# A change to a kernel

A Trainium2 kernel in raw Bass. Each change is traced through the code before it is run; then its result is given, and at the end why.

## The inputs

From the reference program:

~~~python
kernel_name = 'mk_decoder_postln_d1_seqx_r8_f05ee3'
~~~

The reference program's inputs, by name, type and shape:

~~~text
x: float32 [8, 128, 256]
ctx_2048: float32 [8, 128, 256]
L0_attn_ln_g: float32 [256]
L0_attn_ln_b: float32 [256]
L0_attn_Wq: float32 [256, 256]
L0_attn_bq: float32 [256]
L0_attn_Wk: float32 [256, 256]
L0_attn_bk: float32 [256]
L0_attn_Wv: float32 [256, 256]
L0_attn_bv: float32 [256]
L0_attn_Wo: float32 [256, 256]
L0_attn_bo: float32 [256]
L0_xattn_ssm_kernel: float32 [16, 256]
L0_xattn_D: float32 [16]
L0_ffn_W_q: float32 [256, 128]
L0_ffn_keys: float32 [2, 64, 64]
L0_ffn_down_embed: float32 [512, 256]
L0_ffn_up_embed: float32 [512, 256]
L0_ffn_gate_w: float32 [256, 1024]
L0_ffn_up_w: float32 [256, 1024]
L0_ffn_down_w: float32 [1024, 256]
~~~

## The kernel

This version passes the check below. Parts that the changes do not touch are left out, as marked.

~~~python
import concourse.bass as bass
from concourse import mybir
from contextlib import ExitStack
import numpy as np
def decoder_layer(nc, x, ctx_in, wq, wk, wv, wo, taps, w_query, keys, down_embed, up_embed, gate_w, up_w, down_w,
                  cols, rows, out):
    fp32 = mybir.dt.float32
    bf16 = mybir.dt.bfloat16
    i32 = mybir.dt.int32
    u32 = mybir.dt.uint32
    ALU = mybir.AluOpType
    ACT = mybir.ActivationFunctionType
    AX = mybir.AxisListType
    P = 128
    B, S, D = x.shape
    KC = D // P
    H = 16
    DH = D // H
    HD = S // H
    HALF = H // KC
    RG = 4
    EPS = 1e-5
    MASKED = -1e30
    ND = HD // 2 + 1
    WR = ND - 2
    YW = HD + WR
    KW = HD + ND - 1
    NPR = ND * HD
    F = gate_w.shape[1]
    FM = F // P
    NE = down_embed.shape[0]
    EC = NE // P
    NK = keys.shape[2]
    TK = 8
    NT = B
    G = 2
    TG = NT // G
    LOWEST = -3.0e38
    WARM = 12
    TG4 = H // 4
    es = ExitStack()
    with es:
        def sb(name, shape, dt=fp32):
            return es.enter_context(nc.sbuf_tensor(name, shape, dt))
        def sem(name):
            return es.enter_context(nc.semaphore(name))
        def over(ap, at, shape, dt=fp32):
            step = [1]
            for m in reversed(shape[2:]):
                step.insert(0, step[0] * m)
            v = bass.AP(ap.tensor, ap.offset + at, [list(ap.ap[0])] + [[a, m] for a, m in zip(step, shape[1:])])
            assert at + step[0] * shape[1] <= int(np.prod(ap.shape[1:]))
            return v if dt == fp32 else v.bitcast(dt)
        x_sb = sb("x_sb", [P, B, D])
        xb_sb = sb("xb_sb", [P, B, D])
        c_sb = sb("c_sb", [P, B, D])
        w_sb = {n: sb(f"w_{n}", [P, KC, D]) for n in ("q", "k", "v", "o")}
# ... lines 58 to 61 left out
        toep = sb("toep", [P, H, D])
        wqr_sb = sb("wqr_sb", [P, KC, P])
        key_sb = sb("key_sb", [P, 2, NK])
        gate_sb = sb("gate_sb", [P, KC, F])
        up_sb = sb("up_sb", [P, KC, F])
        down_sb = sb("down_sb", [P, FM, D])
        de_sb = sb("de_sb", [P, EC, D])
        deT = sb("deT", [P, KC, NE])
        ue_sb = sb("ue_sb", [P, EC, D])
        ident = sb("ident", [P, P])
        anti = sb("anti", [P, P])
# ... lines 73 to 77 left out
        power = sb("power", [P, B])
        iota_i = sb("iota_i", [P, NK], i32)
        iota_f = sb("iota_f", [P, NK])
        stat1 = sb("stat1", [P, B, 6])
        mv1 = sb("mv1", [P, B, 2])
        var1 = sb("var1", [P, B])
        rstd1 = sb("rstd1", [P, B])
        xh = sb("xh", [P, 2, D])
        xnT = sb("xnT", [P, 2, KC, P])
        qT = sb("qT", [P, 2, KC, 2, P])
        kT = sb("kT", [P, 2, KC, P])
        qT_bf = sb("qT_bf", [P, KC, 2, P], bf16)
        kT_bf = sb("kT_bf", [P, KC, P], bf16)
        vext = sb("vext", [P, 2, H, DH + 1])
        negmax = sb("negmax", [P, RG, KC, 2], bf16)
        shift = sb("shift", [P, RG, KC * 2, P], bf16)
        shift32 = shift[:, :, :, :].rearrange("p r h q -> p (r h q)").bitcast(fp32)
        pT = sb("pT", [P, RG, KC, 2, P])
        rsum = sb("rsum", [P, H])
        av = sb("av", [P, D])
        avT = sb("avT", [P, KC, P])
        res = sb("res", [P, D])
        stat2 = sb("stat2", [P, 6])
        mv2 = sb("mv2", [P, 2])
        var2 = sb("var2", [P, 1])
        rstd2 = sb("rstd2", [P, 1])
        x1 = sb("x1", [P, B, D])
        kk = sb("kk", [P, KC, H, B, KW])
        kv = sb("kv", [P, 2, KC, 2, B, ND, HD])
        Y = sb("Y", [P, KC, H, B, ND, YW])
        QW = WR + HD + ND - 1
        qq = over(toep[:, :, :], 0, [P, 2, KC, H, QW])
        z = [over(pT[:, :, :, :, :], 0, [P, KC, TK, H, HD]),
             over(kv[:, :, :, :, :, :, :], 0, [P, KC, TK, H, HD])]
        res2 = over(shift32, 0, [P, 2, D])
        stat3 = sb("stat3", [P, 6])
        mv3 = sb("mv3", [P, 2])
        var3 = sb("var3", [P, 1])
        rstd3 = sb("rstd3", [P, 1])
        x2 = xb_sb
        x2T = over(c_sb[:, :, :], 0, [P, KC, B, P])
        qm_home = x_sb[:, :, :]
        qm = over(qm_home, 0, [P, 2 * B * P])
        rt = over(kk[:, :, :, :, :], 0, [P, NT, 2, NK])
# ... lines 122 to 126 left out
        m8 = sb("m8", [P, NT, TK])
        pair_r = over(kk[:, :, :, :, :], 1536, [P, NT, TK, TK])
        sel = over(kk[:, :, :, :, :], 2048, [P, NT, TK, TK])
        ew = over(Y[:, :, :, :, :, :], 8192, [P, NT, TK, TK])
        tmp = over(kk[:, :, :, :, :], 2560, [P, NT, TK, TK])
        zs = sb("zs", [P, NT])
        rz = sb("rz", [P, NT])
        p511 = sb("p511", [P, NT])
        cnt = sb("cnt", [P, NT, TK])
        cx = sb("cx", [P, NT, TK])
        rk = over(qm_home, 0, [P, 2, TK, NK])
        rank = over(Y[:, :, :, :, :, :], 8704, [P, NT, NK])
        ex = sb("ex", [P, NT, TK])
        ey = over(Y[:, :, :, :, :, :], 9216, [P, NT, NK])
        hT = Y[:, :, :, :, :, :].rearrange("p a b c d e -> p (a b c d e)")[:, 0:FM * B * P].rearrange(
            "p (m t) -> p m t", m=FM)
        pd = toep[:, :, :].rearrange("p h l -> p (h l)").rearrange("p (t a b) -> p t a b", t=NT, a=TK)
        gs = over(Y[:, :, :, :, :, :], 9728, [P, 2, 512])
        es_t = over(Y[:, :, :, :, :, :], 10752, [P, 2, NE])
        cT = over(Y[:, :, :, :, :, :], 11776, [P, 2, EC, P])
        res4 = over(Y[:, :, :, :, :, :], 12800, [P, 2, D])
        stat4 = sb("stat4", [P, 6])
        mv4 = sb("mv4", [P, 2])
        var4 = sb("var4", [P, 1])
        rstd4 = sb("rstd4", [P, 1])
        y_out = over(Y[:, :, :, :, :, :], 13312, [P, 2, D])
        ps = es.enter_context(nc.psum_tensor("ps", [P, 8, 512], fp32))
        sc_ps = ps[:, 0:RG, :]
        xT_ps = ps[:, 4, 0:D].rearrange("p (c t) -> p c t", c=KC)
# ... lines 156 to 161 left out
        CW = B * NPR
        conv_ps = ps[:, 7, 0:CW]
        names = """qkb_r crev_r l_x0 l_x1 l_cols l_rows l_toep0 l_toep1 l_toep2 l_toep3 l_ctx l_wq l_wk l_wv l_wo l_wqr l_key l_gate
        l_up l_down l_de l_ue consts id_r pool_o dve_o ones xb mv1_r var1_r rstd1_r ctxT kk_r toep_r kv_r conv_mm conv_ev y_r
        xh_r xT_r xnT_r kp_r qp0_r v_r q_r k_r vv_r sc_r max_r shift_r st_r p_r pv_r av_r avT_r avTs_r wo_r res_r var2_r
        rstd2_r x1_r x1T_r qq_r z_r red_r var3_r rstd3_r x2_r x2T_r x2Ts_r qp_r qm_r rt_r rts_r gu_r gs_r h_r
        ein_r ex_r pd_r ed_r es_r c_r cT_r cTs_r o_r var4_r rstd4_r yo_r stored f8_r cx_r rk_r rank_r pd1_r pd2_r pd3_r exz_r pm_r act_o deT_ps deT_r qm0""".split()
        s = {n: sem(n) for n in names}
        def view(ap, dims, off=0):
            return bass.AP(ap.tensor, ap.offset + off, [list(ap.ap[0])] + dims)
        def bc(ap, axis, n):
            a = ap.unsqueeze(axis)
            shape = list(a.shape)
            shape[axis] = n
            return a.to_broadcast(shape)
        blk = es.enter_context(nc.Block())
        @blk.sync
        def _(sp):
            xr = x.rearrange("b t d -> t b d")
            def chunks(w):
                return w.rearrange("(c p) n -> p c n", p=P)
            sp.dma_start(x_sb[:, 0:2, :], xr[:, 0:2, :]).then_inc(s["l_x0"], 16)
            for n, w in (("k", wk), ("q", wq), ("v", wv)):
                sp.dma_start(w_sb[n][:, :, :], chunks(w)).then_inc(s[f"l_w{n}"], 16)
            sp.dma_start(c_sb[:, :, :], ctx_in.rearrange("b t d -> t b d")).then_inc(s["l_ctx"], 16)
            W = taps.shape[1]
            for g in range(TG4):
                h0 = 4 * g
                sp.dma_start(toep[:, h0:h0 + 4, :], bass.AP(taps.tensor, taps.offset + h0 * W, [[1, P], [W, 4], [1, D]])
                             ).then_inc(s[f"l_toep{g}"], 16)
                if g == 0:
                    sp.dma_start(x_sb[:, 2:B, :], xr[:, 2:B, :]).then_inc(s["l_x1"], 16)
                    sp.dma_start(w_sb["o"][:, :, :], chunks(wo)).then_inc(s["l_wo"], 16)
            sp.dma_start(wqr_sb[:, :, :], chunks(w_query)).then_inc(s["l_wqr"], 16)
            for e in range(2):
                sp.dma_start(key_sb[64 * e:64 * e + 64, :, :], keys.rearrange("t d k -> d t k")
                             ).then_inc(s["l_key"], 16)
            for n, t, w in (("de", de_sb, down_embed), ("gate", gate_sb, gate_w), ("up", up_sb, up_w),
                            ("down", down_sb, down_w), ("ue", ue_sb, up_embed)):
                sp.dma_start(t[:, :, :], chunks(w)).then_inc(s[f"l_{n}"], 16)
            for t in range(NT):
                sp.wait_ge(s["yo_r"], t + 1)
                sp.dma_start(out[t, :, :], y_out[:, t % 2, :]).then_inc(s["stored"], 16)
                sp.wait_ge(s["stored"], 16 * (t + 1))
        @blk.gpsimd
        def _(pool):
            n = [0]
            def link(ins):
                n[0] += 1
                ins.then_inc(s["pool_o"], 1)
                pool.wait_ge(s["pool_o"], n[0])
# ... lines 213 to 228 left out
            def attn_rstd(b):
                pool.wait_ge(s["var2_r"], b + 1)
                nc.gpsimd.tensor_tensor(rstd2[:, :], var2[:, :], power[:, 0:1], ALU.pow).then_inc(s["rstd2_r"], 1)
            for b in range(B):
# ... lines 233 to 256 left out
                if b == 0:
# ... lines 258 to 261 left out
                    nc.gpsimd.tensor_tensor(xb_sb[:, :, :], x_sb[:, :, :], bc(bo_row[:, :], 1, B), ALU.add
                                            ).then_inc(s["xb"], 1)
                    nc.gpsimd.iota(iota_i[:, :], pattern=[[1, NK]], base=0, channel_multiplier=0).then_inc(s["pool_o"], 1)
                    n[0] += 1
                    pool.wait_ge(s["pool_o"], n[0])
                    nc.gpsimd.tensor_copy(iota_f[:, :], iota_i[:, :]).then_inc(s["consts"], 1)
                pool.wait_ge(s["conv_ev"], 2 * KC * (b + 1))
                for c in range(KC):
                    yv = Y[:, c, 2 * b:2 * b + 2, :, 1:1 + WR, :].rearrange("p h b d i -> p (h b) d i")
                    nc.gpsimd.tensor_copy(yv[:, :, :, 0:WR], yv[:, :, :, HD:YW]).then_inc(s["y_r"], 1)
            pool.wait_ge(s["xh_r"], B)
            nc.gpsimd.memset(qm, 0.0).then_inc(s["qm0"], 1)
            attn_rstd(B - 1)
            for b in range(B):
                pool.wait_ge(s["var3_r"], b + 1)
                nc.gpsimd.tensor_tensor(rstd3[:, :], var3[:, :], power[:, 0:1], ALU.pow).then_inc(s["rstd3_r"], 1)
            def ranks(t):
                if t == 0:
                    pool.wait_ge(s["f8_r"], 1)
                if t >= 2:
                    pool.wait_ge(s["rank_r"], t - 1)
                for k in range(TK):
                    nc.gpsimd.tensor_scalar(rk[:, t % 2, k, :], iota_f[:, :], f8[:, t, 1, k:k + 1], float(TK - k),
                                            ALU.is_equal, ALU.mult).then_inc(s["rk_r"], 1)
            def rank_and_count(t):
                pool.wait_ge(s["rank_r"], t + 1)
                if t == 0:
                    pool.wait_ge(s["cx_r"], 1)
                nc.gpsimd.tensor_tensor(pd[:, t, :, :], bc(rank[:, t, :], 1, TK), bc(cx[:, t, :], 2, NK), ALU.add
                                        ).then_inc(s["pd1_r"], 1)
            def weigh(t):
                pool.wait_ge(s["pd2_r"], t + 1)
                if t == 0:
                    pool.wait_ge(s["exz_r"], 1)
                nc.gpsimd.tensor_tensor(pd[:, t, :, :], pd[:, t, :, :], bc(ex[:, t, :], 2, NK), ALU.mult
                                        ).then_inc(s["pd3_r"], 1)
            def last_rstd(t):
                pool.wait_ge(s["var4_r"], t + 1)
                nc.gpsimd.tensor_tensor(rstd4[:, :], var4[:, :], power[:, 0:1], ALU.pow).then_inc(s["rstd4_r"], 1)
            ranks(0)
            ranks(1)
            rank_and_count(0)
            ranks(2)
            weigh(0)
            for t in range(NT):
                if t + 1 < NT:
                    rank_and_count(t + 1)
                if t + 3 < NT:
                    ranks(t + 3)
                if t + 1 < NT:
                    weigh(t + 1)
                if t >= 1:
                    last_rstd(t - 1)
            last_rstd(NT - 1)
        @blk.scalar
        def _(act):
# ... lines 318 to 349 left out
            def conv_out(h, c):
                act.wait_ge(s["conv_mm"], KC * h + c + 1)
                nc.scalar.copy(Y[:, c, h, :, :, WR:YW].rearrange("p b d i -> p (b d) i"),
                               conv_ps.rearrange("p (b i) -> p b i", i=HD)).then_inc(s["conv_ev"], 1)
# ... lines 354 to 381 left out
            act.wait_ge(s["avT_r"], B)
            nc.scalar.copy(avT[:, :, :], avT_ps).then_inc(s["avTs_r"], 1)
            act.wait_ge(s["deT_ps"], 1)
            for c in range(KC):
                nc.scalar.copy(deT[:, c, :], ps[:, c, :]).then_inc(s["deT_r"], 1)
            def cross_query_rows(b):
                act.wait_ge(s["x1T_r"], b + 1)
                if b >= 2:
                    act.wait_ge(s["z_r"], 2 * KC * (b - 1))
                src = ps[:, 2 + b % 2, 0:D].rearrange("p (c h i) -> p (c h) i", c=KC, h=H)
                dst = qq[:, b % 2, :, :, :].rearrange("p c h i -> p (c h) i")
                nc.scalar.copy(dst[:, :, WR:WR + HD], src).then_inc(s["qq_r"], 1)
                nc.scalar.copy(dst[:, :, WR + HD:QW], src[:, :, 0:ND - 1]).then_inc(s["qq_r"], 1)
                nc.scalar.copy(dst[:, :, 0:WR], src[:, :, HD - WR:HD]).then_inc(s["qq_r"], 1)
            def x2_cols(b):
                act.wait_ge(s["x2T_r"], b + 1)
                nc.scalar.copy(x2T[:, :, b, :], ps[:, 6, 0:D].rearrange("p (c t) -> p c t", c=KC)
                               ).then_inc(s["x2Ts_r"], 1)
            def route_cols(b):
                act.wait_ge(s["qp_r"], b + 1)
                if b == 0:
                    act.wait_ge(s["qm0"], 1)
                cols = qm[:, 2 * P * b:2 * P * (b + 1)].rearrange("p (t e) -> p t e", e=2)
                for e in range(2):
                    nc.scalar.copy(cols[64 * e:64 * e + 64, :, e], ps[64 * e:64 * e + 64, 7, 0:P]
                                   ).then_inc(s["qm_r"], 1)
            cross_query_rows(0)
            cross_query_rows(1)
            for b in range(B):
                if b + 2 < B:
                    cross_query_rows(b + 2)
                if b >= 1:
                    x2_cols(b - 1)
                if b >= 2:
                    route_cols(b - 2)
            def gate_silu(u):
                act.wait_ge(s["gu_r"], u + 1)
                if u >= 2:
                    act.wait_ge(s["h_r"], u - 1)
                nc.scalar.activation(gs[:, u % 2, :], ps[:, 2 + 2 * (u % 3), :], ACT.Silu).then_inc(s["gs_r"], 1)
            gate_silu(0)
            x2_cols(B - 1)
            route_cols(B - 2)
            gate_silu(1)
            route_cols(B - 1)
            act.wait_ge(s["rt_r"], 1)
            for i in range(2):
                nc.scalar.copy(rt[:, 4 * i:4 * i + 4, :, :].rearrange("p t a k -> p (t a k)"), ps[:, i, :]
                               ).then_inc(s["rts_r"], 1)
            for u in range(2, G * FM):
                gate_silu(u)
                if u == 10:
                    act.wait_ge(s["ein_r"], 3)
                    nc.scalar.activation(ew[:, :, :, :].rearrange("p t a b -> p (t a b)"),
                                         ew[:, :, :, :].rearrange("p t a b -> p (t a b)"), ACT.Exp
                                         ).then_inc(s["ex_r"], 1)
                    nc.scalar.activation(ex[:, :, :], ex[:, :, :], ACT.Exp).then_inc(s["ex_r"], 1)
                    nc.scalar.activation(ey[:, :, :], ey[:, :, :], ACT.Exp).then_inc(s["ex_r"], 1)
            def gate_expert(t):
                act.wait_ge(s["ed_r"], t + 1)
                if t >= 2:
                    act.wait_ge(s["cT_r"], t - 1)
                nc.scalar.activation(es_t[:, t % 2, :], ps[:, 6 + t % 2, :], ACT.Silu).then_inc(s["es_r"], 1)
            gate_expert(0)
            for t in range(NT):
                if t + 1 < NT:
                    gate_expert(t + 1)
                act.wait_ge(s["cT_r"], t + 1)
                if t >= 2:
                    act.wait_ge(s["o_r"], t - 1)
                nc.scalar.copy(cT[:, t % 2, :, :].rearrange("p c t -> p (c t)"), ps[:, 4 + t % 2, :]
                               ).then_inc(s["cTs_r"], 1)
        @blk.vector
        def _(dve):
            n = [0]
            def link(ins):
                n[0] += 1
                ins.then_inc(s["dve_o"], 1)
                dve.wait_ge(s["dve_o"], n[0])
            V = nc.vector
            def stats1(b):
                link(V.bn_stats(stat1[:, b, :], x_sb[:, b, :]))
                V.bn_aggr(mv1[:, b, :], stat1[:, b, :]).then_inc(s["mv1_r"], 1)
            def xhat(b):
                if b >= 2:
# ... lines 467 to 515 left out
            def attn_out(b):
                dve.wait_ge(s["rstd2_r"], b + 1)
                V.tensor_scalar(x1[:, b, :], res[:, :], mv2[:, 0:1], rstd2[:, :], ALU.subtract, ALU.mult
                                ).then_inc(s["x1_r"], 1)
# ... lines 520 to 577 left out
            def cross_products(b, c):
                if c == 0:
                    dve.wait_ge(s["qq_r"], 3 * (b + 1))
                    if b == 0:
                        dve.wait_ge(s["y_r"], KC * B)
                    if b >= 2:
                        dve.wait_ge(s["red_r"], b - 1)
                row = B * ND * YW
                yb = Y[:, c, :, b, :, :]
                q0 = qq[:, b % 2, c, :, :]
                V.tensor_tensor(z[b % 2][:, c, 0:ND, :, :], view(yb, [[YW, ND], [row, H], [1, HD]], WR),
                                view(q0, [[1, ND], [QW, H], [1, HD]], WR), ALU.mult).then_inc(s["z_r"], 1)
                V.tensor_tensor(z[b % 2][:, c, ND:TK, :, :], view(yb, [[YW - 1, WR], [row, H], [1, HD]], YW + WR - 1),
                                view(q0, [[-1, WR], [QW, H], [1, HD]], WR - 1), ALU.mult).then_inc(s["z_r"], 1)
# ... lines 592 to 611 left out
                    cross_products(b + 2, 1)
            def hidden(u):
                dve.wait_ge(s["gs_r"], u + 1)
                g, m = divmod(u, FM)
                V.tensor_tensor(hT[:, m, 512 * g:512 * (g + 1)], ps[:, 3 + 2 * (u % 3), :], gs[:, u % 2, :], ALU.mult
                                ).then_inc(s["h_r"], 1)
            hidden(0)
            hidden(1)
            dve.wait_ge(s["rts_r"], 2)
            dve.wait_ge(s["consts"], 4)
            for u in range(NT):
# ... lines 623 to 628 left out
            link(V.tensor_tensor(pair[:, :, :, :], bc(v8[:, :, 0, :], 3, TK), bc(v8[:, :, 1, :], 2, TK), ALU.add))
            V.tensor_copy(f8[:, :, :, :], i8[:, :, :, :]).then_inc(s["f8_r"], 1)
            dve.wait_ge(s["f8_r"], 1)
            hidden(8)
# ... lines 633 to 650 left out
            V.tensor_reduce(cx[:, :, :], tmp[:, :, :, :], AX.X, ALU.add).then_inc(s["cx_r"], 1)
# ... lines 652 to 664 left out
            link(V.tensor_tensor(p511[:, :], p511[:, :], rz[:, :], ALU.mult))
            V.tensor_tensor(ex[:, :, :], ex[:, :, :], bc(rz[:, :], 2, TK), ALU.mult).then_inc(s["exz_r"], 1)
            hidden(13)
            def rank_sum(t):
                dve.wait_ge(s["rk_r"], TK * (t + 1))
                V.tensor_reduce(rank[:, t, :], view(rk[:, t % 2, :, :], [[1, NK], [NK, TK]]), AX.X, ALU.add
                                ).then_inc(s["rank_r"], 1)
            def select(t):
                dve.wait_ge(s["pd1_r"], t + 1)
                V.scalar_tensor_tensor(pd[:, t, :, :], pd[:, t, :, :], TK + 0.5, bc(ey[:, t, :], 1, TK),
                                       ALU.is_gt, ALU.mult).then_inc(s["pd2_r"], 1)
            def combine(t):
                dve.wait_ge(s["pd3_r"], t + 1)
                link(V.tensor_copy(pd[:, t, TK - 1, NK - 1:NK], p511[:, t:t + 1]))
                dve.wait_ge(s["es_r"], t + 1)
                V.tensor_tensor(es_t[:, t % 2, :], es_t[:, t % 2, :], pd[:, t, :, :].rearrange("p a b -> p (a b)"),
                                ALU.mult).then_inc(s["c_r"], 1)
            rank_sum(0)
            rank_sum(1)
            hidden(14)
            select(0)
            rank_sum(2)
            hidden(15)
            def last_norm(t):
                dve.wait_ge(s["o_r"], t + 1)
                r = res4[:, t % 2, :]
                link(V.tensor_tensor(r, ps[:, t % 2, 0:D], x2[:, t, :], ALU.add))
                link(V.bn_stats(stat4[:, :], r))
                link(V.bn_aggr(mv4[:, :], stat4[:, :]))
                V.tensor_scalar(var4[:, :], mv4[:, 1:2], EPS, None, ALU.add).then_inc(s["var4_r"], 1)
                dve.wait_ge(s["rstd4_r"], t + 1)
                if t >= 2:
                    dve.wait_ge(s["stored"], 16 * (t - 1))
                V.tensor_scalar(y_out[:, t % 2, :], r, mv4[:, 0:1], rstd4[:, :], ALU.subtract, ALU.mult
                                ).then_inc(s["yo_r"], 1)
            for t in range(NT):
                if t + 1 < NT:
                    select(t + 1)
                if t + 3 < NT:
                    rank_sum(t + 3)
                combine(t)
                if t >= 1:
                    last_norm(t - 1)
            last_norm(NT - 1)
        @blk.tensor
        def _(pe):
            M = nc.tensor.matmul
            T = nc.tensor.transpose
# ... lines 713 to 817 left out
            def keep_warm(n, bank):
                for _ in range(n):
                    M(ps[:, bank, :], ones_bf[:, :], bc(ones_bf[:, :], 1, 4), start=True, stop=True)
# ... lines 821 to 867 left out
            def cross_queries(b):
                pe.wait_ge(s["x1_r"], b + 1)
                if b >= 2:
                    pe.wait_ge(s["qq_r"], 3 * (b - 1))
                for c in range(KC):
                    last = T(ps[:, 2 + b % 2, c * P:(c + 1) * P], x1[:, b, c * P:(c + 1) * P], ident[:, :])
                last.then_inc(s["x1T_r"], 1)
# ... lines 875 to 883 left out
            def x2_transpose(b):
                pe.wait_ge(s["x2_r"], b + 1)
                if b >= 1:
                    pe.wait_ge(s["x2Ts_r"], b)
                for c in range(KC):
                    last = T(ps[:, 6, c * P:(c + 1) * P], x2[:, b, c * P:(c + 1) * P], ident[:, :])
                last.then_inc(s["x2T_r"], 1)
            def route_query(b):
                pe.wait_ge(s["x2Ts_r"], b + 1)
                if b >= 1:
                    pe.wait_ge(s["qm_r"], 2 * b)
                else:
                    pe.wait_ge(s["l_wqr"], 16)
                for c in range(KC):
                    last = M(ps[:, 7, 0:P], wqr_sb[:, c, :], x2T[:, c, b, :], start=(c == 0), stop=(c == KC - 1))
                last.then_inc(s["qp_r"], 1)
            cross_queries(0)
            cross_queries(1)
# ... lines 902 to 906 left out
                    x2_transpose(b - 1)
                if b >= 2:
                    route_query(b - 2)
            def gate_up(u):
                g, m = divmod(u, FM)
                if u == 0:
                    pe.wait_ge(s["l_gate"], 16)
                    pe.wait_ge(s["l_up"], 16)
                if u == 1:
                    pe.wait_ge(s["x2_r"], B)
                if u == 2:
                    pe.wait_ge(s["qm_r"], 2 * B)
                if u >= 3:
                    pe.wait_ge(s["h_r"], u - 2)
                for a, w in enumerate((gate_sb, up_sb)):
                    for k in range(KC):
                        last = M(ps[:, 2 + 2 * (u % 3) + a, :], w[:, k, m * P:(m + 1) * P],
                                 x2T[:, k, TG * g:TG * (g + 1), :].rearrange("p b t -> p (b t)"), start=(k == 0),
                                 stop=(k == KC - 1))
                last.then_inc(s["gu_r"], 1)
            gate_up(0)
            x2_transpose(B - 1)
            route_query(B - 2)
            gate_up(1)
            route_query(B - 1)
            pe.wait_ge(s["deT_r"], KC)
            pe.wait_ge(s["qm_r"], 2 * B)
            pe.wait_ge(s["l_key"], 32)
            for t in range(NT):
# ... lines 936 to 942 left out
            def expert_in(t):
                if t >= 2:
                    pe.wait_ge(s["es_r"], t - 1)
                for k in range(KC):
                    last = M(ps[:, 6 + t % 2, :], x2T[:, k, t, :], deT[:, k, :], start=(k == 0), stop=(k == KC - 1))
                last.then_inc(s["ed_r"], 1)
            pe.wait_ge(s["h_r"], G * FM)
            pe.wait_ge(s["rts_r"], 2)
            pe.wait_ge(s["l_down"], 16)
            pe.wait_ge(s["l_ue"], 16)
            expert_in(0)
            for t in range(NT):
                if t + 1 < NT:
                    expert_in(t + 1)
                pe.wait_ge(s["c_r"], t + 1)
                if t >= 2:
                    pe.wait_ge(s["cTs_r"], t - 1)
                for e in range(EC):
                    last = T(ps[:, 4 + t % 2, e * P:(e + 1) * P], es_t[:, t % 2, e * P:(e + 1) * P], ident[:, :])
                last.then_inc(s["cT_r"], 1)
                if t >= 2:
                    pe.wait_ge(s["yo_r"], t - 1)
                for m in range(FM):
                    M(ps[:, t % 2, 0:D], hT[:, m, t * P:(t + 1) * P], down_sb[:, m, :], start=(m == 0), stop=False)
                pe.wait_ge(s["cTs_r"], t + 1)
                for e in range(EC):
                    last = M(ps[:, t % 2, 0:D], cT[:, t % 2, e, :], ue_sb[:, e, :], start=False, stop=(e == EC - 1))
                last.then_inc(s["o_r"], 1)
def kernel(**inputs):
    import numpy as np
    import concourse.bacc as bacc
    from concourse.bass_utils import run_bass_kernel_spmd
    names = ['x', 'ctx_2048', 'L0_attn_Wq', 'L0_attn_Wk', 'L0_attn_Wv', 'L0_attn_Wo', 'L0_xattn_ssm_kernel',
             'L0_ffn_W_q', 'L0_ffn_keys', 'L0_ffn_down_embed', 'L0_ffn_up_embed', 'L0_ffn_gate_w', 'L0_ffn_up_w',
             'L0_ffn_down_w']
    data = {name: np.ascontiguousarray(inputs[name]) for name in names}
    taps = data['L0_xattn_ssm_kernel']
    data['L0_xattn_ssm_kernel'] = np.concatenate([np.zeros((taps.shape[0], 127), taps.dtype), taps], axis=1)
    per_channel = [inputs[f'L0_attn_{n}'] for n in ('ln_g', 'ln_b', 'bq', 'bk')]
    data['columns'] = np.ascontiguousarray(np.stack([v.reshape(-1, 128).T for v in per_channel], axis=1))
    data['rows'] = np.concatenate([inputs[n].reshape(-1) for n in ('L0_attn_bv', 'L0_attn_bo', 'L0_xattn_D')])
    nc = bacc.Bacc("TRN2", target_bir_lowering=False, num_devices=1)
    arrays = {f"in_{name}": a for name, a in data.items()}
    args = [nc.dram_tensor(name, a.shape, mybir.dt.from_np(a.dtype), kind="ExternalInput").ap()
            for name, a in arrays.items()]
    shape = tuple(inputs['x'].shape)
    args.append(nc.dram_tensor("out_0", shape, mybir.dt.float32, kind="ExternalOutput").ap())
    decoder_layer(nc, *args)
    r = run_bass_kernel_spmd(nc, [arrays], core_ids=[0])
    return r.results[0]["out_0"]
~~~

## The check

Each version is built for the chip and then run in the instruction-level simulator with its race detector on. The run must end, and the outputs must be finite and agree with the reference within bounds. A version can fail by a data race, a semaphore race, a deadlock, NaN or inf, wrong values, a read of memory that it has not written, or a refusal by the build. The simulator fills memory that was never written with NaN and refuses most reads of bytes that still belong to an earlier tile.

## Change 1, to the kernel above

~~~diff
--- before.py
+++ after.py
@@ -5,6 +5,7 @@
 def decoder_layer(nc, x, ctx_in, wq, wk, wv, wo, taps, w_query, keys, down_embed, up_embed, gate_w, up_w, down_w,
                   cols, rows, out):
     fp32 = mybir.dt.float32
+    f32r = mybir.dt.float32r
     bf16 = mybir.dt.bfloat16
     i32 = mybir.dt.int32
     u32 = mybir.dt.uint32
@@ -40,8 +41,11 @@
     TG4 = H // 4
     es = ExitStack()
     with es:
+        where = {}
         def sb(name, shape, dt=fp32):
-            return es.enter_context(nc.sbuf_tensor(name, shape, dt))
+            t = es.enter_context(nc.sbuf_tensor(name, shape, dt))
+            where[name] = nc.sbuf_base - int(np.prod(shape[1:])) * (2 if dt == bf16 else 4)
+            return t
         def sem(name):
             return es.enter_context(nc.semaphore(name))
         def over(ap, at, shape, dt=fp32):
@@ -51,6 +55,8 @@
             v = bass.AP(ap.tensor, ap.offset + at, [list(ap.ap[0])] + [[a, m] for a, m in zip(step, shape[1:])])
             assert at + step[0] * shape[1] <= int(np.prod(ap.shape[1:]))
             return v if dt == fp32 else v.bitcast(dt)
+        def at(name, home, off, shape, dt=fp32):
+            return nc.alloc_sbuf_tensor_at(name, shape, dt, offset=where[home] + 4 * off)
         x_sb = sb("x_sb", [P, B, D])
         xb_sb = sb("xb_sb", [P, B, D])
         c_sb = sb("c_sb", [P, B, D])
@@ -66,7 +72,6 @@
         up_sb = sb("up_sb", [P, KC, F])
         down_sb = sb("down_sb", [P, FM, D])
         de_sb = sb("de_sb", [P, EC, D])
-        deT = sb("deT", [P, KC, NE])
         ue_sb = sb("ue_sb", [P, EC, D])
         ident = sb("ident", [P, P])
         anti = sb("anti", [P, P])
@@ -78,10 +83,6 @@
         power = sb("power", [P, B])
         iota_i = sb("iota_i", [P, NK], i32)
         iota_f = sb("iota_f", [P, NK])
-        stat1 = sb("stat1", [P, B, 6])
-        mv1 = sb("mv1", [P, B, 2])
-        var1 = sb("var1", [P, B])
-        rstd1 = sb("rstd1", [P, B])
         xh = sb("xh", [P, 2, D])
         xnT = sb("xnT", [P, 2, KC, P])
         qT = sb("qT", [P, 2, KC, 2, P])
@@ -89,33 +90,38 @@
         qT_bf = sb("qT_bf", [P, KC, 2, P], bf16)
         kT_bf = sb("kT_bf", [P, KC, P], bf16)
         vext = sb("vext", [P, 2, H, DH + 1])
-        negmax = sb("negmax", [P, RG, KC, 2], bf16)
         shift = sb("shift", [P, RG, KC * 2, P], bf16)
-        shift32 = shift[:, :, :, :].rearrange("p r h q -> p (r h q)").bitcast(fp32)
-        pT = sb("pT", [P, RG, KC, 2, P])
-        rsum = sb("rsum", [P, H])
         av = sb("av", [P, D])
         avT = sb("avT", [P, KC, P])
         res = sb("res", [P, D])
+        negmax = sb("negmax", [P, RG, KC, 2], bf16)
+        stat1 = sb("stat1", [P, B, 6])
+        mv1 = sb("mv1", [P, B, 2])
+        var1 = sb("var1", [P, B])
+        rstd1 = sb("rstd1", [P, B])
+        rsum = sb("rsum", [P, H])
         stat2 = sb("stat2", [P, 6])
         mv2 = sb("mv2", [P, 2])
         var2 = sb("var2", [P, 1])
         rstd2 = sb("rstd2", [P, 1])
+        Y = sb("Y", [P, KC, H, B, ND, YW])
+        pT = sb("pT", [P, RG, KC, 2, P])
+        kv = sb("kv", [P, 2, KC, 2, B, ND, HD])
         x1 = sb("x1", [P, B, D])
         kk = sb("kk", [P, KC, H, B, KW])
-        kv = sb("kv", [P, 2, KC, 2, B, ND, HD])
-        Y = sb("Y", [P, KC, H, B, ND, YW])
         QW = WR + HD + ND - 1
-        qq = over(toep[:, :, :], 0, [P, 2, KC, H, QW])
+        qq = at("qq", "kT", 0, [P, 2, KC, H, QW])
         z = [over(pT[:, :, :, :, :], 0, [P, KC, TK, H, HD]),
              over(kv[:, :, :, :, :, :, :], 0, [P, KC, TK, H, HD])]
-        res2 = over(shift32, 0, [P, 2, D])
+        res2 = at("res2", "kT", 960, [P, 2, D])
         stat3 = sb("stat3", [P, 6])
         mv3 = sb("mv3", [P, 2])
         var3 = sb("var3", [P, 1])
         rstd3 = sb("rstd3", [P, 1])
         x2 = xb_sb
-        x2T = over(c_sb[:, :, :], 0, [P, KC, B, P])
+        x2T = at("x2T", "av", 96, [P, 2, KC, P])
+        x2T_hi = at("x2T_hi", "c_sb", 0, [P, KC, B, P], f32r)
+        x2T_lo = at("x2T_lo", "w_q", 0, [P, KC, B, P], f32r)
         qm_home = x_sb[:, :, :]
         qm = over(qm_home, 0, [P, 2 * B * P])
         rt = over(kk[:, :, :, :, :], 0, [P, NT, 2, NK])
@@ -127,7 +133,7 @@
         m8 = sb("m8", [P, NT, TK])
         pair_r = over(kk[:, :, :, :, :], 1536, [P, NT, TK, TK])
         sel = over(kk[:, :, :, :, :], 2048, [P, NT, TK, TK])
-        ew = over(Y[:, :, :, :, :, :], 8192, [P, NT, TK, TK])
+        ew = at("ew", "de_sb", 0, [P, NT, TK, TK])
         tmp = over(kk[:, :, :, :, :], 2560, [P, NT, TK, TK])
         zs = sb("zs", [P, NT])
         rz = sb("rz", [P, NT])
@@ -135,21 +141,35 @@
         cnt = sb("cnt", [P, NT, TK])
         cx = sb("cx", [P, NT, TK])
         rk = over(qm_home, 0, [P, 2, TK, NK])
-        rank = over(Y[:, :, :, :, :, :], 8704, [P, NT, NK])
+        rank = at("rank", "de_sb", 512, [P, NT, NK])
         ex = sb("ex", [P, NT, TK])
-        ey = over(Y[:, :, :, :, :, :], 9216, [P, NT, NK])
-        hT = Y[:, :, :, :, :, :].rearrange("p a b c d e -> p (a b c d e)")[:, 0:FM * B * P].rearrange(
-            "p (m t) -> p m t", m=FM)
-        pd = toep[:, :, :].rearrange("p h l -> p (h l)").rearrange("p (t a b) -> p t a b", t=NT, a=TK)
-        gs = over(Y[:, :, :, :, :, :], 9728, [P, 2, 512])
-        es_t = over(Y[:, :, :, :, :, :], 10752, [P, 2, NE])
-        cT = over(Y[:, :, :, :, :, :], 11776, [P, 2, EC, P])
-        res4 = over(Y[:, :, :, :, :, :], 12800, [P, 2, D])
+        ey = at("ey", "av", 96, [P, NT, NK])
+        FT = FM * B * P
+        hT_hi = at("hT_hi", "Y", 0, [P, FM, B * P], f32r)
+        hT_lo = at("hT_lo", "Y", FT, [P, FM, B * P], f32r)
+        pd = at("pd", "Y", 2 * FT, [P, NT, TK, NK])
+        gs = at("gs", "kT", 0, [P, 3, 512])
+        deT = at("deT", "toep", 3072, [P, KC, NE])
+        deT_hi = sb("deT_hi", [P, KC, NE], f32r)
+        deT_lo = at("deT_lo", "kT", 1536, [P, KC, NE], f32r)
+        W1 = KC * F
+        gate_hi = at("gate_hi", "toep", 0, [P, KC, F], f32r)
+        gate_lo = at("gate_lo", "toep", W1, [P, KC, F], f32r)
+        up_hi = at("up_hi", "gate_sb", 0, [P, KC, F], f32r)
+        up_lo = at("up_lo", "xh", 0, [P, KC, F], f32r)
+        down_hi = at("down_hi", "up_sb", 0, [P, FM, D], f32r)
+        down_lo = at("down_lo", "kk", 0, [P, FM, D], f32r)
+        ue_hi = at("ue_hi", "down_sb", 0, [P, EC, D], f32r)
+        ue_lo = at("ue_lo", "down_sb", EC * D, [P, EC, D], f32r)
+        es_t = at("es_t", "toep", 0, [P, 2, NE])
+        cT_hi = at("cT_hi", "toep", 1024, [P, 2, EC, P], f32r)
+        cT_lo = at("cT_lo", "toep", 2048, [P, 2, EC, P], f32r)
+        y_out = at("y_out", "toep", 3072, [P, 2, D])
+        res4 = at("res4", "toep", 3584, [P, 2, D])
         stat4 = sb("stat4", [P, 6])
         mv4 = sb("mv4", [P, 2])
         var4 = sb("var4", [P, 1])
         rstd4 = sb("rstd4", [P, 1])
-        y_out = over(Y[:, :, :, :, :, :], 13312, [P, 2, D])
         ps = es.enter_context(nc.psum_tensor("ps", [P, 8, 512], fp32))
         sc_ps = ps[:, 0:RG, :]
         xT_ps = ps[:, 4, 0:D].rearrange("p (c t) -> p c t", c=KC)
@@ -165,7 +185,12 @@
         l_up l_down l_de l_ue consts id_r pool_o dve_o ones xb mv1_r var1_r rstd1_r ctxT kk_r toep_r kv_r conv_mm conv_ev y_r
         xh_r xT_r xnT_r kp_r qp0_r v_r q_r k_r vv_r sc_r max_r shift_r st_r p_r pv_r av_r avT_r avTs_r wo_r res_r var2_r
         rstd2_r x1_r x1T_r qq_r z_r red_r var3_r rstd3_r x2_r x2T_r x2Ts_r qp_r qm_r rt_r rts_r gu_r gs_r h_r
-        ein_r ex_r pd_r ed_r es_r c_r cT_r cTs_r o_r var4_r rstd4_r yo_r stored f8_r cx_r rk_r rank_r pd1_r pd2_r pd3_r exz_r pm_r act_o deT_ps deT_r qm0""".split()
+        ein_r ex_r pd_r ed_r es_r c_r cT_r cTs_r o_r var4_r rstd4_r yo_r stored f8_r cx_r rk_r rank_r pd1_r pd2_r pd3_r exz_r pm_r act_o deT_ps deT_r deT_lo_r qm0 wide_hi_r
+        wide_lo_r x2T_lo_r down_hi_r down_lo_r ue_hi_r ue_lo_r h_hi_r h_lo_r cT_lo_r""".split()
+        def piece(w, i):
+            return w[:, :, :].rearrange("p c n -> p (c n)")[:, 512 * i:512 * (i + 1)]
+        wide = [(piece(gate_sb, i), piece(gate_hi, i), piece(gate_lo, i)) for i in range(4)] + [
+            (piece(up_sb, i), piece(up_hi, i), piece(up_lo, i)) for i in range(4)]
         s = {n: sem(n) for n in names}
         def view(ap, dims, off=0):
             return bass.AP(ap.tensor, ap.offset + off, [list(ap.ap[0])] + dims)
@@ -272,9 +297,27 @@
             pool.wait_ge(s["xh_r"], B)
             nc.gpsimd.memset(qm, 0.0).then_inc(s["qm0"], 1)
             attn_rstd(B - 1)
+            for c in range(KC):
+                pool.wait_ge(s["deT_r"], 2 * (c + 1))
+                nc.gpsimd.tensor_tensor(deT_lo[:, c, :], deT[:, c, :], deT_hi[:, c, :], ALU.subtract
+                                        ).then_inc(s["deT_lo_r"], 1)
+            def wide_low(i):
+                pool.wait_ge(s["wide_hi_r"], i + 1)
+                w, hi, lo = wide[i]
+                nc.gpsimd.tensor_tensor(lo, w, hi, ALU.subtract).then_inc(s["wide_lo_r"], 1)
+            def x2_low(b):
+                pool.wait_ge(s["x2Ts_r"], 2 * (b + 1))
+                nc.gpsimd.tensor_tensor(x2T_lo[:, :, b, :], x2T[:, b % 2, :, :], x2T_hi[:, :, b, :], ALU.subtract
+                                        ).then_inc(s["x2T_lo_r"], 1)
+            wide_low(0)
             for b in range(B):
                 pool.wait_ge(s["var3_r"], b + 1)
                 nc.gpsimd.tensor_tensor(rstd3[:, :], var3[:, :], power[:, 0:1], ALU.pow).then_inc(s["rstd3_r"], 1)
+                if b + 1 < len(wide):
+                    wide_low(b + 1)
+                if b >= 1:
+                    x2_low(b - 1)
+            x2_low(B - 1)
             def ranks(t):
                 if t == 0:
                     pool.wait_ge(s["f8_r"], 1)
@@ -303,13 +346,16 @@
             rank_and_count(0)
             ranks(2)
             weigh(0)
+            rank_and_count(1)
+            ranks(3)
+            weigh(1)
             for t in range(NT):
-                if t + 1 < NT:
-                    rank_and_count(t + 1)
-                if t + 3 < NT:
-                    ranks(t + 3)
-                if t + 1 < NT:
-                    weigh(t + 1)
+                if t + 2 < NT:
+                    rank_and_count(t + 2)
+                if t + 4 < NT:
+                    ranks(t + 4)
+                if t + 2 < NT:
+                    weigh(t + 2)
                 if t >= 1:
                     last_rstd(t - 1)
             last_rstd(NT - 1)
@@ -384,6 +430,7 @@
             act.wait_ge(s["deT_ps"], 1)
             for c in range(KC):
                 nc.scalar.copy(deT[:, c, :], ps[:, c, :]).then_inc(s["deT_r"], 1)
+                nc.scalar.copy(deT_hi[:, c, :], ps[:, c, :]).then_inc(s["deT_r"], 1)
             def cross_query_rows(b):
                 act.wait_ge(s["x1T_r"], b + 1)
                 if b >= 2:
@@ -395,8 +442,22 @@
                 nc.scalar.copy(dst[:, :, 0:WR], src[:, :, HD - WR:HD]).then_inc(s["qq_r"], 1)
             def x2_cols(b):
                 act.wait_ge(s["x2T_r"], b + 1)
-                nc.scalar.copy(x2T[:, :, b, :], ps[:, 6, 0:D].rearrange("p (c t) -> p c t", c=KC)
-                               ).then_inc(s["x2Ts_r"], 1)
+                if b >= 2:
+                    act.wait_ge(s["qp_r"], b - 1)
+                    act.wait_ge(s["x2T_lo_r"], b - 1)
+                src = ps[:, 6, 0:D].rearrange("p (c t) -> p c t", c=KC)
+                nc.scalar.copy(x2T[:, b % 2, :, :], src).then_inc(s["x2Ts_r"], 1)
+                nc.scalar.copy(x2T_hi[:, :, b, :], src).then_inc(s["x2Ts_r"], 1)
+            def wide_high(i):
+                if i == 0:
+                    act.wait_ge(s["l_gate"], 16)
+                    act.wait_ge(s["l_up"], 16)
+                if i == 3:
+                    act.wait_ge(s["deT_lo_r"], KC)
+                if i == 4:
+                    act.wait_ge(s["wide_lo_r"], 4)
+                w, hi, lo = wide[i]
+                nc.scalar.copy(hi, w).then_inc(s["wide_hi_r"], 1)
             def route_cols(b):
                 act.wait_ge(s["qp_r"], b + 1)
                 if b == 0:
@@ -407,22 +468,30 @@
                                    ).then_inc(s["qm_r"], 1)
             cross_query_rows(0)
             cross_query_rows(1)
+            wide_high(0)
             for b in range(B):
                 if b + 2 < B:
                     cross_query_rows(b + 2)
+                if b + 1 < len(wide):
+                    wide_high(b + 1)
                 if b >= 1:
                     x2_cols(b - 1)
                 if b >= 2:
                     route_cols(b - 2)
             def gate_silu(u):
                 act.wait_ge(s["gu_r"], u + 1)
-                if u >= 2:
-                    act.wait_ge(s["h_r"], u - 1)
-                nc.scalar.activation(gs[:, u % 2, :], ps[:, 2 + 2 * (u % 3), :], ACT.Silu).then_inc(s["gs_r"], 1)
+                if u >= 3:
+                    act.wait_ge(s["h_lo_r"], u - 2)
+                nc.scalar.activation(gs[:, u % 3, :], ps[:, 2 + 2 * (u % 3), :], ACT.Silu).then_inc(s["gs_r"], 1)
+            def hidden_high(u):
+                act.wait_ge(s["h_r"], u + 1)
+                g, m = divmod(u, FM)
+                nc.scalar.copy(hT_hi[:, m, 512 * g:512 * (g + 1)], gs[:, u % 3, :]).then_inc(s["h_hi_r"], 1)
             gate_silu(0)
             x2_cols(B - 1)
             route_cols(B - 2)
             gate_silu(1)
+            hidden_high(0)
             route_cols(B - 1)
             act.wait_ge(s["rt_r"], 1)
             for i in range(2):
@@ -430,6 +499,12 @@
                                ).then_inc(s["rts_r"], 1)
             for u in range(2, G * FM):
                 gate_silu(u)
+                hidden_high(u - 1)
+                if 2 <= u < 6:
+                    if u == 2:
+                        act.wait_ge(s["l_down"], 16)
+                        act.wait_ge(s["wide_lo_r"], 8)
+                    nc.scalar.copy(piece(down_hi, u - 2), piece(down_sb, u - 2)).then_inc(s["down_hi_r"], 1)
                 if u == 10:
                     act.wait_ge(s["ein_r"], 3)
                     nc.scalar.activation(ew[:, :, :, :].rearrange("p t a b -> p (t a b)"),
@@ -442,15 +517,20 @@
                 if t >= 2:
                     act.wait_ge(s["cT_r"], t - 1)
                 nc.scalar.activation(es_t[:, t % 2, :], ps[:, 6 + t % 2, :], ACT.Silu).then_inc(s["es_r"], 1)
+            hidden_high(G * FM - 1)
+            act.wait_ge(s["down_lo_r"], 4)
+            act.wait_ge(s["l_ue"], 16)
+            nc.scalar.copy(ue_hi[:, :, :], ue_sb[:, :, :]).then_inc(s["ue_hi_r"], 1)
             gate_expert(0)
+            gate_expert(1)
             for t in range(NT):
-                if t + 1 < NT:
-                    gate_expert(t + 1)
                 act.wait_ge(s["cT_r"], t + 1)
                 if t >= 2:
                     act.wait_ge(s["o_r"], t - 1)
-                nc.scalar.copy(cT[:, t % 2, :, :].rearrange("p c t -> p (c t)"), ps[:, 4 + t % 2, :]
+                nc.scalar.copy(cT_hi[:, t % 2, :, :].rearrange("p c t -> p (c t)"), ps[:, 4 + t % 2, :]
                                ).then_inc(s["cTs_r"], 1)
+                if t + 2 < NT:
+                    gate_expert(t + 2)
         @blk.vector
         def _(dve):
             n = [0]
@@ -612,9 +692,15 @@
                     cross_products(b + 2, 1)
             def hidden(u):
                 dve.wait_ge(s["gs_r"], u + 1)
+                V.tensor_tensor(gs[:, u % 3, :], ps[:, 3 + 2 * (u % 3), :], gs[:, u % 3, :], ALU.mult
+                                ).then_inc(s["h_r"], 1)
+                if u >= 1:
+                    hidden_low(u - 1)
+            def hidden_low(u):
+                dve.wait_ge(s["h_hi_r"], u + 1)
                 g, m = divmod(u, FM)
-                V.tensor_tensor(hT[:, m, 512 * g:512 * (g + 1)], ps[:, 3 + 2 * (u % 3), :], gs[:, u % 2, :], ALU.mult
-                                ).then_inc(s["h_r"], 1)
+                V.tensor_tensor(hT_lo[:, m, 512 * g:512 * (g + 1)], gs[:, u % 3, :],
+                                hT_hi[:, m, 512 * g:512 * (g + 1)], ALU.subtract).then_inc(s["h_lo_r"], 1)
             hidden(0)
             hidden(1)
             dve.wait_ge(s["rts_r"], 2)
@@ -665,6 +751,10 @@
             link(V.tensor_tensor(p511[:, :], p511[:, :], rz[:, :], ALU.mult))
             V.tensor_tensor(ex[:, :, :], ex[:, :, :], bc(rz[:, :], 2, TK), ALU.mult).then_inc(s["exz_r"], 1)
             hidden(13)
+            for i in range(4):
+                dve.wait_ge(s["down_hi_r"], i + 1)
+                V.tensor_tensor(piece(down_lo, i), piece(down_sb, i), piece(down_hi, i), ALU.subtract
+                                ).then_inc(s["down_lo_r"], 1)
             def rank_sum(t):
                 dve.wait_ge(s["rk_r"], TK * (t + 1))
                 V.tensor_reduce(rank[:, t, :], view(rk[:, t % 2, :, :], [[1, NK], [NK, TK]]), AX.X, ALU.add
@@ -685,6 +775,9 @@
             select(0)
             rank_sum(2)
             hidden(15)
+            hidden_low(15)
+            dve.wait_ge(s["ue_hi_r"], 1)
+            V.tensor_tensor(ue_lo[:, :, :], ue_sb[:, :, :], ue_hi[:, :, :], ALU.subtract).then_inc(s["ue_lo_r"], 1)
             def last_norm(t):
                 dve.wait_ge(s["o_r"], t + 1)
                 r = res4[:, t % 2, :]
@@ -697,12 +790,22 @@
                     dve.wait_ge(s["stored"], 16 * (t - 1))
                 V.tensor_scalar(y_out[:, t % 2, :], r, mv4[:, 0:1], rstd4[:, :], ALU.subtract, ALU.mult
                                 ).then_inc(s["yo_r"], 1)
+            def combined_low(t):
+                dve.wait_ge(s["cTs_r"], t + 1)
+                V.tensor_tensor(cT_lo[:, t % 2, :, :].rearrange("p c t -> p (c t)"), ps[:, 4 + t % 2, :],
+                                cT_hi[:, t % 2, :, :].rearrange("p c t -> p (c t)"), ALU.subtract
+                                ).then_inc(s["cT_lo_r"], 1)
+            select(1)
+            rank_sum(3)
+            combine(0)
             for t in range(NT):
+                combined_low(t)
+                if t + 2 < NT:
+                    select(t + 2)
                 if t + 1 < NT:
-                    select(t + 1)
-                if t + 3 < NT:
-                    rank_sum(t + 3)
-                combine(t)
+                    combine(t + 1)
+                if t + 4 < NT:
+                    rank_sum(t + 4)
                 if t >= 1:
                     last_norm(t - 1)
             last_norm(NT - 1)
@@ -884,18 +987,18 @@
             def x2_transpose(b):
                 pe.wait_ge(s["x2_r"], b + 1)
                 if b >= 1:
-                    pe.wait_ge(s["x2Ts_r"], b)
+                    pe.wait_ge(s["x2Ts_r"], 2 * b)
                 for c in range(KC):
                     last = T(ps[:, 6, c * P:(c + 1) * P], x2[:, b, c * P:(c + 1) * P], ident[:, :])
                 last.then_inc(s["x2T_r"], 1)
             def route_query(b):
-                pe.wait_ge(s["x2Ts_r"], b + 1)
+                pe.wait_ge(s["x2Ts_r"], 2 * b + 1)
                 if b >= 1:
                     pe.wait_ge(s["qm_r"], 2 * b)
                 else:
                     pe.wait_ge(s["l_wqr"], 16)
                 for c in range(KC):
-                    last = M(ps[:, 7, 0:P], wqr_sb[:, c, :], x2T[:, c, b, :], start=(c == 0), stop=(c == KC - 1))
+                    last = M(ps[:, 7, 0:P], wqr_sb[:, c, :], x2T[:, b % 2, c, :], start=(c == 0), stop=(c == KC - 1))
                 last.then_inc(s["qp_r"], 1)
             cross_queries(0)
             cross_queries(1)
@@ -907,29 +1010,37 @@
                     x2_transpose(b - 1)
                 if b >= 2:
                     route_query(b - 2)
+            def split_products(dst, terms, start=True, stop=True):
+                for i, (a_hi, a_lo, b_hi, b_lo) in enumerate(terms):
+                    M(dst, a_lo, b_hi, start=(start and i == 0), stop=False)
+                    M(dst, a_hi, b_hi, start=False, stop=False)
+                    last = M(dst, a_hi, b_lo, start=False, stop=(stop and i == len(terms) - 1))
+                return last
             def gate_up(u):
                 g, m = divmod(u, FM)
                 if u == 0:
-                    pe.wait_ge(s["l_gate"], 16)
-                    pe.wait_ge(s["l_up"], 16)
+                    pe.wait_ge(s["wide_lo_r"], 8)
+                if m == 0:
+                    pe.wait_ge(s["x2T_lo_r"], TG * (g + 1))
                 if u == 1:
                     pe.wait_ge(s["x2_r"], B)
                 if u == 2:
                     pe.wait_ge(s["qm_r"], 2 * B)
                 if u >= 3:
                     pe.wait_ge(s["h_r"], u - 2)
-                for a, w in enumerate((gate_sb, up_sb)):
-                    for k in range(KC):
-                        last = M(ps[:, 2 + 2 * (u % 3) + a, :], w[:, k, m * P:(m + 1) * P],
-                                 x2T[:, k, TG * g:TG * (g + 1), :].rearrange("p b t -> p (b t)"), start=(k == 0),
-                                 stop=(k == KC - 1))
+                for a, (hi, lo) in enumerate(((gate_hi, gate_lo), (up_hi, up_lo))):
+                    ms = slice(m * P, (m + 1) * P)
+                    gt = slice(TG * g, TG * (g + 1))
+                    last = split_products(ps[:, 2 + 2 * (u % 3) + a, :], [
+                        (hi[:, k, ms], lo[:, k, ms], x2T_hi[:, k, gt, :].rearrange("p b t -> p (b t)"),
+                         x2T_lo[:, k, gt, :].rearrange("p b t -> p (b t)")) for k in range(KC)])
                 last.then_inc(s["gu_r"], 1)
             gate_up(0)
             x2_transpose(B - 1)
             route_query(B - 2)
             gate_up(1)
             route_query(B - 1)
-            pe.wait_ge(s["deT_r"], KC)
+            pe.wait_ge(s["deT_lo_r"], KC)
             pe.wait_ge(s["qm_r"], 2 * B)
             pe.wait_ge(s["l_key"], 32)
             for t in range(NT):
@@ -943,30 +1054,39 @@
             def expert_in(t):
                 if t >= 2:
                     pe.wait_ge(s["es_r"], t - 1)
-                for k in range(KC):
-                    last = M(ps[:, 6 + t % 2, :], x2T[:, k, t, :], deT[:, k, :], start=(k == 0), stop=(k == KC - 1))
+                last = split_products(ps[:, 6 + t % 2, :], [
+                    (x2T_hi[:, k, t, :], x2T_lo[:, k, t, :], deT_hi[:, k, :], deT_lo[:, k, :]) for k in range(KC)])
                 last.then_inc(s["ed_r"], 1)
-            pe.wait_ge(s["h_r"], G * FM)
-            pe.wait_ge(s["rts_r"], 2)
-            pe.wait_ge(s["l_down"], 16)
-            pe.wait_ge(s["l_ue"], 16)
-            expert_in(0)
-            for t in range(NT):
-                if t + 1 < NT:
-                    expert_in(t + 1)
+            def expert_transpose(t):
                 pe.wait_ge(s["c_r"], t + 1)
                 if t >= 2:
-                    pe.wait_ge(s["cTs_r"], t - 1)
+                    pe.wait_ge(s["cT_lo_r"], t - 1)
                 for e in range(EC):
                     last = T(ps[:, 4 + t % 2, e * P:(e + 1) * P], es_t[:, t % 2, e * P:(e + 1) * P], ident[:, :])
                 last.then_inc(s["cT_r"], 1)
+            pe.wait_ge(s["h_r"], G * FM)
+            pe.wait_ge(s["rts_r"], 2)
+            expert_in(0)
+            expert_in(1)
+            expert_transpose(0)
+            pe.wait_ge(s["down_lo_r"], 4)
+            pe.wait_ge(s["h_lo_r"], G * FM)
+            for t in range(NT):
+                if t + 1 < NT:
+                    expert_transpose(t + 1)
                 if t >= 2:
                     pe.wait_ge(s["yo_r"], t - 1)
-                for m in range(FM):
-                    M(ps[:, t % 2, 0:D], hT[:, m, t * P:(t + 1) * P], down_sb[:, m, :], start=(m == 0), stop=False)
-                pe.wait_ge(s["cTs_r"], t + 1)
-                for e in range(EC):
-                    last = M(ps[:, t % 2, 0:D], cT[:, t % 2, e, :], ue_sb[:, e, :], start=False, stop=(e == EC - 1))
+                ts = slice(t * P, (t + 1) * P)
+                split_products(ps[:, t % 2, 0:D], [(hT_hi[:, m, ts], hT_lo[:, m, ts], down_hi[:, m, :],
+                                                    down_lo[:, m, :]) for m in range(FM)], stop=False)
+                if t + 2 < NT:
+                    expert_in(t + 2)
+                pe.wait_ge(s["cT_lo_r"], t + 1)
+                if t == 0:
+                    pe.wait_ge(s["ue_lo_r"], 1)
+                last = split_products(ps[:, t % 2, 0:D], [(cT_hi[:, t % 2, e, :], cT_lo[:, t % 2, e, :],
+                                                           ue_hi[:, e, :], ue_lo[:, e, :]) for e in range(EC)],
+                                      start=False)
                 last.then_inc(s["o_r"], 1)
 def kernel(**inputs):
     import numpy as np
~~~

### Trace

1. Hunks in diff order.
- `f32r`, `where`, `at()`: tensors placed at a named home plus an offset in floats.
- `deT` moves to toep+3072. The small statistics tiles, `Y`, `pT` and `kv` are reordered.
- `qq`, `res2`, `gs`, `deT_lo`, `x2T`, `ey` go to the kT/av area. `x2T_hi` goes on `c_sb`, `x2T_lo` on `w_q`.
- `ew`, `rank` go on `de_sb`. `hT_hi`, `hT_lo`, `pd` go from `Y` on.
- Hi/lo pairs are added for gate, up, down and ue. `es_t`, `cT_hi`, `cT_lo`, `y_out`, `res4` go on `toep`.
- Semaphores are added for each split.
- Pool: `deT_lo`, `wide_low`, `x2_low`, tail order.
- ACT: second `deT_r` copy, `wide_high`, two `x2Ts_r` per b, three-slot `gs`, `hidden_high`, `down_hi`, `ue_hi`, tail.
- DVE: in-place `hidden`, `hidden_low`, `down_lo`, `ue_lo`, `combined_low`, tail.
- PE: `split_products`, new waits, `expert_transpose`, tail.

2. Sizes. Piece counts and loops imply B=8, D=256, KC=2, F=1024, FM=8, NE=512, EC=4, NK=64, S=128, HD=8, ND=5, YW=11. In floats: Y 14080, pT 2048, kv 2560, x1 2048, toep 4096, kk 3072. `pd` ends at 16384+4096 = 20480, inside Y+pT+kv+x1 = 20736. `up_lo` is 2048 = xh 512 + xnT 512 + qT 1024. `x2T_lo` is 2048 = four weights of 512. Every home and spanned tile is a multiple of 32 bytes, so the back-computed bases hold. Allocation loses `deT` and gains `deT_hi`: no growth.

3. The kT run: kT 0..512, qT_bf to 768, kT_bf to 896, vext to 1440, shift to 2464, av to 2720, avT to 2976, res to 3232. `qq` is 0..960, `res2` 960..1472, `gs` 0..1536, `deT_lo` 1536..2560, and `x2T` and `ey` both 2560..3072. ACT writes `qq` only after `avT_r` 8, when the PE has finished the scores and values matmuls, as far as the printed order shows.

4. `gs` over `qq` and `res2`: can `gate_silu(0)` hit `qq` slot 1 (480..960)? It writes 0..512. It needs gate_up(0), which waits `wide_lo_r` 8, and wide_low(7) follows `var3_r` 7. The DVE issues `cross_products(7, 1)` in its iteration 5, before that statistic by the loop shape (cross_res itself is left out). gate_silu(1) writes 512..1024, over res2, but gate_up(1) waits `x2_r` 8. That alias is ordered.

5. `deT` against `gate_lo`: gate_lo covers toep 2048..4096, so pieces 2 and 3 land on `deT`. wide_low(2) on Pool comes after both deT_lo subtractions on Pool. Is completion forced? Pool's rstd3 for b=0 follows them. The DVE needs it before a later var3, and Pool waits `var3_r` 2 before wide_low(2). Each Q7 core also keeps its own 16 partitions, as the Trainium skill's GPSIMD page says, and the accesses are partition-aligned. Ordered.

6. Wide splits. `up_hi` overwrites `gate_sb` after `wide_lo_r` 4, when Pool has read all four gate pieces. `down_hi` overwrites `up_sb` after `wide_lo_r` 8. `ue_hi` overwrites `down_sb` after `down_lo_r` 4. `ue_lo` (down_sb+1024..2048) is written by DVE after its own down_lo reads and after `ue_hi_r`. `down_lo` covers kk 0..2048 after hidden(13); rt and pair_r belong to earlier DVE work there, though the lines using them are partly left out.

7. Cross-loop deadlock? Pool at b=k sits behind x2_low(k-2), which needs x2_cols(k-2) in ACT iteration k-1. That sits behind cross_query_rows(k+1), needing `z_r` 4k, so products(k-1), issued by DVE in iteration k-3. wide_high(4) in ACT iteration 3 needs wide_low(3) in Pool iteration 2, fed by wide_high(3) in ACT iteration 2. Last: x2_cols(7) needs `qp_r` 6 and `x2T_lo_r` 6, both produced in loop iteration 7. gate_up(0) needs `x2T_lo_r` 4 and gate_up(8) needs 8, from x2_low(7), which waits `x2Ts_r` 16. No cycle.

8. x2T slots: x2_cols(2) rewrites slot 0 after `qp_r` 1 and `x2T_lo_r` 1, so both readers are done. route_query(b) waits 2b+1, the first copy of b. x2_transpose(b) waits 2b, both copies of b-1.

9. Could `ey` overwrite x2T slot 1 before x2_low(7) reads it? hidden(8) waits `gs_r` 9, hence `gu_r` 9, hence gate_up(8), which waited `x2T_lo_r` 8. The write of ey is left out; the printed hidden(8) precedes the region that feeds `ein_r`. Not shown to fail.

10. Hidden chain. u=0: silu, product in place (`h_r` 1), hidden_high(0) (`h_hi_r` 1), hidden_low(0) inside hidden(1) (`h_lo_r` 1). gate_silu(3) reuses slot 0 after `h_lo_r` 1, which covers both readers. u=9: gate_silu(9) waits 7, hidden_low(6), issued in hidden(7). u=15: `h_lo_r` 13 comes from hidden(13). hidden_low(15) waits `h_hi_r` 16, given by the last hidden_high. PE reuses banks after `h_r` u-2, the last PSUM reader. hidden_high(0) before route_cols(7) on ACT needs only DVE hidden(0), which needs gate_silu(0). It closes.

11. Operands: each new tensor_tensor has at most one PSUM input, Pool has none, and ACT only reads PSUM here. Every matmul with f32r operands has both sides f32r, written by copies or subtractions into f32r tensors. Each output is at most 512 fp32 in one bank. `split_products` sets start on the first lo·hi product only, and the tail continues with `start=False` in bank t%2 while expert_in(t+2) uses bank 6+t%2: the zero region is per bank, so the sum survives. Dropping lo·lo is a very small error, and routing still uses fp32 x2T.

12. Tail, t=0: DVE select(1), rank_sum(3), combine(0) need `pd1_r` 2, `rk_r` 32, `pd3_r` 1, `es_r` 1. Pool gives them before its loop. combined_low(0) waits `cTs_r` 1 from ACT after transpose(0). combine(1) needs `pd3_r` 2, and PE transpose(1) follows on `c_r` 2. expert_in(2) needs `es_r` 1.
t=1: ACT copies on `cT_r` 2. DVE combined_low(1), select(3) free Pool's weigh(3), and Pool reaches last_rstd(0), which last_norm(0) awaits.
t=2: PE needs `yo_r` 1, already produced, and ACT needs `o_r` 1.
t=7: no further selects, and last_norm(6) then last_norm(7) match Pool's order. No cycle.

13. Tail slots: transpose(t) waits `cT_lo_r` t-1, so ACT and DVE have both read that bank. cT_lo reuse is covered because ACT waited `o_r` t-1 before `cTs_r`. The DVE reads bank 4+t%2 after ACT finishes. gate_expert(t+2) writes es_t after `cT_r` t+1. `es_t` over gate_hi: `ed_r` 1 follows all gate_up matmuls in PE order, and the TensorE page states that matmuls complete in program order.

14. `hT_lo` covers the end of Y, pT and 256 floats of kv, first written after the cross work. `pd` covers kv and x1 after `rank_r` 1, far later. `ew` and `rank` take de_sb after its transposes.

15. Weighing: no printed line gives a fault. The riskiest access is gate_silu(0) writing `gs` over `qq` slot 1, closed by `pe.wait_ge(s["wide_lo_r"], 8)`. Remaining doubt lies in left-out lines (ey, early toep and shift readers) and in builder acceptance of f32r placement. The forecast is a pass.

Verdict before the run: it passes the check (chance of passing: 77 in 100).

### Result

The version passed the check.

## Why change 1 passed

A near version read memory that it had not written, or went out of bounds:

~~~text
RuntimeError: Attempt to read data for sbuf tensor deT_lo_62 (id: 88) accessed memory that's potentially conflicting with
  - ey_56 (line 59, 
~~~

From that version to this one:

~~~diff
--- before.py
+++ after.py
@@ -120,5 +120,5 @@
         rstd3 = sb("rstd3", [P, 1])
         x2 = xb_sb
-        x2T = at("x2T", "av", 32, [P, 2, KC, P])
+        x2T = at("x2T", "av", 96, [P, 2, KC, P])
         x2T_hi = at("x2T_hi", "c_sb", 0, [P, KC, B, P], f32r)
         x2T_lo = at("x2T_lo", "w_q", 0, [P, KC, B, P], f32r)
@@ -144,5 +144,5 @@
         rank = at("rank", "de_sb", 512, [P, NT, NK])
         ex = sb("ex", [P, NT, TK])
-        ey = at("ey", "av", 32, [P, NT, NK])
+        ey = at("ey", "av", 96, [P, NT, NK])
         FT = FM * B * P
         hT_hi = at("hT_hi", "Y", 0, [P, FM, B * P], f32r)
~~~

The easiest place to break is the joint inside the `kT` run between `deT_lo` and the tiles placed from `av`. In floats from `kT`: kT 512, qT_bf 256, kT_bf 128, vext 544 and shift 1024 put `av` at 2464. `deT_lo` covers 1536 to 2560. `ey = at("ey", "av", 96, ...)` therefore starts at 2560, exactly at its end, and `x2T` starts there too.

With 32, `ey` covers 2496 to 3008 and lies on the last 64 floats of `deT_lo`. These are both long-lived. Pool writes `deT_lo` before the `var3_r` loop, `ey` is filled during the hidden work, and `expert_in` reads `deT_lo[:, k, :]` only after `h_r` has reached `G * FM`. The read thus meets bytes that `ey` has taken, which is the pair the message names. `x2T` at 32 would overlap the same 64 floats; the part of the message shown does not name it.

The rule comes from the message and the printed shapes: aliases placed by hand must not overlap while both are live. Semaphores order the accesses but cannot restore overwritten values. The other reuses are sequential: for example, `gs` over `qq` waits on `wide_lo_r` 8 through `gate_up(0)`.

On a chip. No chip run of this version is shown, and a pass in the simulator leaves that open.

The trace in hindsight. The forecast was right. Step 3 decides it: it places `deT_lo` at 1536..2560 and `x2T` and `ey` at 2560..3072, and both ranges recount correctly. It did not mark that zero-gap joint as the risk; step 15 named `gs` over `qq` instead.

Step 7 is false in "both produced in loop iteration 7": `qp_r` 6 comes from `route_query(5)` in iteration 7, but `x2T_lo_r` 6 comes from `x2_low(5)` in Pool iteration 6. Step 12 is false in "Pool gives them before its loop" as far as `es_r` 1 goes: Pool gives `pd1_r` 2, `rk_r` 32 and `pd3_r` 1, but `es_r` 1 comes from `gate_expert(0)` on ACT. The conclusion of no cycle stands in both steps.

Steps 3, 4, 6, 9 and 14 rested partly on left-out lines. The pass settles, for the simulator, the doubts about `ey`, the early readers and the build's acceptance of the `f32r` tensors.

To carry over. When tiles are placed by hand at offsets from different homes, convert every range to one base, padding and bf16 sizes included, and compare the ends of all tiles live together, above all one written early and read late.
